# A change to a kernel

A Trainium2 kernel in raw Bass. Each change is traced through the code before it is run; then its result is given, and at the end why.

## The inputs

From the reference program:

~~~python
kernel_name = 'mk_adaln_attn_ffn_d1_seqx_r8_682e4a'
~~~

The reference program's inputs, by name, type and shape:

~~~text
x: float32 [4, 256, 256]
fside_BxSxS_0: float32 [4, 256, 256]
cond_512: float32 [4, 64]
L0_cond_w: float32 [256]
L0_cond_u: float32 [256]
L0_attn_w_qkv: float32 [768, 256]
L0_attn_b_qkv: float32 [768]
L0_attn_w_out: float32 [256, 256]
L0_attn_b_out: float32 [256]
L0_cond2_w: float32 [256]
L0_cond2_u: float32 [256]
L0_ffn_W_up: float32 [1024, 256]
L0_ffn_W_gate: float32 [1024, 256]
L0_ffn_W_down: float32 [256, 1024]
~~~

## The kernel

This version passes the check below. Parts that the changes do not touch are left out, as marked.

~~~python
import math
from contextlib import ExitStack
import concourse.bass as bass
from concourse import mybir
from concourse.alu_op_type import AluOpType as ALU
ACT = mybir.ActivationFunctionType
AX = mybir.AxisListType
F32 = mybir.dt.float32
F16 = mybir.dt.float16
BF16 = mybir.dt.bfloat16
P = 128
B, T, C = 4, 256, 256
TD = 64
H, HD = 16, 16
E = 1024
CT = C // P
QT = T // P
ET = E // P
EG = 2
NG = ET // EG
CW = CT * T
HP = H // 2
NJ = HP // CT
NT = 6
PAIR = 2 * HD
SOFTMAX_SCALE = HD ** -0.5
CLAMP = 30.0
EXP_CLAMP = math.exp(CLAMP)
DEN_MIN = 1e-8
QUANT_EPS = 1e-8
X_SCALE = 16.0
ROUND = 1.5 * 2 ** 23
MASKED = -1e30
STACK = 64
ROW_MAX = STACK - 1
HALF_ONES = 0x3C003C00
V_W, V_U, V_BQ, V_BK, V_BO, V_BV, V_COLS = 0, 4, 8, 10, 12, 14, 16
def build(nc, x_d, k_d, cond_d, vec_d, wqkv_d, wo_d, wup_d, wgate_d, wdown_d, out_d):
    with ExitStack() as ctx:
        def sb(name, shape, dt=F32):
            return ctx.enter_context(nc.sbuf_tensor(name, shape, dt))
        def sem(name):
            return ctx.enter_context(nc.semaphore(name))
# ... lines 44 to 93 left out
        hid = sb("hid", [P, 2, EG, T])
        hid_hi = sb("hid_hi", [P, 2, EG, T], F16)
        hid_lo = sb("hid_lo", [P, 2, EG, T], F16)
        wide = [ctx.enter_context(nc.psum_tensor(f"wide{i}", [P, 2, 512], F32)) for i in range(2)]
        attn_ps = ctx.enter_context(nc.psum_tensor("attn_ps", [P, QT, 512], F32))
        acc_ps = ctx.enter_context(nc.psum_tensor("acc_ps", [P, CT, T], F32))
        turn_ps = ctx.enter_context(nc.psum_tensor("turn_ps", [P, CT, T], F32))
# ... lines 101 to 114 left out
        fwd_done = [sem(f"fwd_done{c}") for c in range(2)]
        bwd_done = [sem(f"bwd_done{c}") for c in range(2)]
        fwd_extra = [sem(f"fwd_extra{c}") for c in range(2)]
        sum_done = [sem(f"sum_done{c}") for c in range(2)]
        den_done = [sem(f"den_done{c}") for c in range(2)]
        log_done = [sem(f"log_done{c}") for c in range(2)]
        rec_done = [sem(f"rec_done{c}") for c in range(2)]
        err_done = [sem(f"err_done{c}") for c in range(2)]
        recn_done = [sem(f"recn_done{c}") for c in range(2)]
        numsig_done, wkv1_done, wkv2_done = (sem(n) for n in ("numsig_done", "wkv1_done", "wkv2_done"))
        qk_done, hi_done, lo_done = ([sem(f"{n}_{side}") for side in "qk"] for n in ("proj_done", "hi_done", "lo_done"))
        v_proj_done, v_copied, stack_ones, stack_in, max_row_in = (
            sem(n) for n in ("v_proj_done", "v_copied", "stack_ones", "stack_in", "max_row_in"))
        score_done, max_done, max_turned, neg_done, score_t_done, prob_done, av_done = (
            sem(n) for n in ("score_done", "max_done", "max_turned", "neg_done", "score_t_done",
                             "prob_done", "av_done"))
        rowlog_done, rowrec_done, heads_t_done, proj_done, x1_done = (
            sem(n) for n in ("rowlog_done", "rowrec_done", "heads_t_done", "proj_done", "x1_done"))
        tanh1_done, x2_done, x2hi_done, x2lo_done = (
            sem(n) for n in ("tanh1_done", "x2_done", "x2hi_done", "x2lo_done"))
        abs_done, abs_total, bo_total, bo_done, scale_done, inv_done, scaled_done, round_done, tern_done = (
            sem(n) for n in ("abs_done", "abs_total", "bo_total", "bo_done", "scale_done", "inv_done",
                             "scaled_done", "round_done", "tern_done"))
        negx_exp, x_log, tanhx_done, silu_done = (
            sem(n) for n in ("negx_exp", "x_log", "tanhx_done", "silu_done"))
        ug_done, hid_done, hidhi_done, hidlo_done, down_done, y_done, y_out_in = (
            sem(n) for n in ("ug_done", "hid_done", "hidhi_done", "hidlo_done",
                             "down_done", "y_done", "y_out_in"))
        SPREAD = ((0, 0), (1, 0), (0, 1))
        def flat(ap):
            return ap.rearrange("p a b -> p (a b)")
        block = ctx.enter_context(nc.Block())
        @block.sync
        def _(sp):
            sp.dma_start(k_t[:, 0], k_d[:, 0]).then_inc(k_in0, 16)
            sp.dma_start(x_t[:, 0], x_d[:, 0]).then_inc(x_in0, 16)
            sp.dma_start(wqkv[:, :, :], wqkv_d).then_inc(wqkv_in, 16)
            sp.dma_start(k_t[:, 1:B], k_d[:, 1:B]).then_inc(k_in, 16)
            sp.dma_start(x_t[:, 1:B], x_d[:, 1:B]).then_inc(x_in, 16)
            for i, w_d in enumerate((wup_d, wgate_d, wdown_d)):
                sp.dma_start(w_raw[i][:, :], w_d).then_inc(w_in[i], 16)
            sp.dma_start(wo[:, :, :], wo_d).then_inc(wo_in, 16)
            sp.wait_ge(zeros_q, 2)
            for b in range(B):
                stack = stacks[b % 2]
                sp.wait_ge(stack_ones, b % 2 + 1)
                if b >= 2:
                    sp.wait_ge(score_t_done, NT * (b - 1))
                for side in (1, 0):
                    sp.wait_ge(hi_done[side], b + 1)
                    for r, parts in enumerate(SPREAD):
                        if parts[side] == 0:
                            sp.dma_start(stack[r::4, side, :, :], halves[:, side, 0, :, :]).then_inc(stack_in, 16)
                    sp.wait_ge(lo_done[side], b + 1)
                    for r, parts in enumerate(SPREAD):
                        if parts[side] == 1:
                            sp.dma_start(stack[r::4, side, :, :], halves[:, side, 1, :, :]).then_inc(stack_in, 16)
                sp.wait_ge(neg_done, b + 1)
                sp.dma_start(stack[ROW_MAX::STACK, 0, :, :], neg_max[:, :]).then_inc(max_row_in, 16)
                if b:
                    sp.wait_ge(y_done, b)
                    sp.dma_start(out_d[:, b - 1], x_t[:, b - 1]).then_inc(y_out_in, 16)
            sp.wait_ge(y_done, B)
            sp.dma_start(out_d[:, B - 1], x_t[:, B - 1]).then_inc(y_out_in, 16)
            sp.wait_ge(y_out_in, 16 * B)
        @block.gpsimd
        def _(pool):
            def values_of_keys(b):
                pool.wait_ge(ek_done, b + 1)
                nc.gpsimd.tensor_tensor(ek[b % 3][:, 0, :], ek[b % 3][:, 1, :], flat(k_t[:, b]),
                                        ALU.mult).then_inc(ekv_done, 1)
            def extra_products(c, b):
                pool.wait_ge(ex_done[c], b + 1)
                nc.gpsimd.tensor_tensor(extra[c][:, 0, :], extra[c][:, 1, :], flat(k_t[:, b]),
                                        ALU.mult).then_inc(prod_done[c], 1)
            def add_extra(c, b):
                pool.wait_ge(prod_done[c], b + 1)
                pool.wait_ge(fwd_done[c], 4 * b + 4)
                nc.gpsimd.tensor_tensor(fwd[c][:, :, :], fwd[c][:, :, :], extra[c][:, :, :],
                                        ALU.add).then_inc(fwd_extra[c], 1)
            def gate_first(b):
                pool.wait_ge(sigx_done, b + 1)
                pool.wait_ge(sum_done[0], b + 1)
                nc.gpsimd.tensor_tensor(fwd[0][:, 0, :], fwd[0][:, 0, :], sig_x[:, b],
                                        ALU.mult).then_inc(numsig_done, 1)
            def bound_weights(i):
                pool.wait_ge(scaled_done, i + 1)
                nc.gpsimd.tensor_scalar(w_raw[i][:, :], w_raw[i][:, :], ROUND + 1.0, ROUND - 1.0,
                                        ALU.min, ALU.max).then_inc(round_done, 1)
            def low_hidden(b, g):
                pool.wait_ge(hidhi_done, NG * b + g + 1)
                if g >= 2:
                    pool.wait_ge(down_done, NG * b + g - 1)
                nc.gpsimd.tensor_tensor(hid_lo[:, g % 2], hid[:, g % 2], hid_hi[:, g % 2],
                                        ALU.subtract).then_inc(hidlo_done, 1)
            nc.gpsimd.memset(identity[:, :], 0.0).then_inc(blank, 1)
            nc.gpsimd.memset(mask_qk[:, :], 0.0).then_inc(blank, 1)
            nc.gpsimd.memset(mask_kq[:, :], 0.0).then_inc(blank, 1)
            nc.gpsimd.memset(ones[:, :], 1.0).then_inc(ident_made, 1)
            for i in range(2):
                nc.gpsimd.memset(stacks[i][:, 0].bitcast(mybir.dt.uint32), 0).then_inc(zeros_q, 1)
                nc.gpsimd.memset(stacks[i][:, 1].bitcast(mybir.dt.uint32), HALF_ONES).then_inc(stack_ones, 1)
            for c in range(2):
# ... lines 218 to 221 left out
            nc.gpsimd.memset(ones_pad[:, PAIR:PAIR + HD], 0.0).then_inc(v_ones, 1)
            pool.wait_ge(blank, 3)
            nc.gpsimd.affine_select(out=identity[:, :], in_=identity[:, :], compare_op=ALU.not_equal, fill=1.0,
                                    base=0, pattern=[[-1, P]], channel_multiplier=1).then_inc(ident_made, 1)
            nc.gpsimd.affine_select(out=mask_qk[:, :], in_=mask_qk[:, :], compare_op=ALU.is_ge, fill=MASKED,
                                    base=0, pattern=[[-1, P]], channel_multiplier=1).then_inc(masks_made, 1)
            nc.gpsimd.affine_select(out=mask_kq[:, :], in_=mask_kq[:, :], compare_op=ALU.is_ge, fill=MASKED,
                                    base=0, pattern=[[1, P]], channel_multiplier=-1).then_inc(masks_made, 1)
            pool.wait_ge(ident_made, 2)
            nc.gpsimd.tensor_copy(identity_b[:, :], identity[:, :]).then_inc(ident_made, 1)
            pool.wait_ge(hi_done[1], 1)
            extra_products(1, 0)
            pool.wait_ge(hi_done[0], 1)
            values_of_keys(1)
            pool.wait_ge(score_done, 1)
            extra_products(0, 1)
            for i in range(3):
                bound_weights(i)
            values_of_keys(2)
            for b in range(1, B):
                more = b + 1 < B
                if more:
                    extra_products(0, b + 1)
                pool.wait_ge(x2lo_done, b)
                if more:
                    add_extra(0, b + 1)
                extra_products(1, b)
                low_hidden(b - 1, 0)
                if b + 2 < B:
                    values_of_keys(b + 2)
                low_hidden(b - 1, 1)
                low_hidden(b - 1, 2)
                if more:
                    gate_first(b + 1)
                low_hidden(b - 1, 3)
        @block.scalar
        def _(act):
            def log_and_exp():
                nc.scalar.preload_act_table_set("natural_log_exp_and_others")
            def key_exp(b):
                if b >= 3:
                    act.wait_ge(fwd_done[1], 4 * (b - 2))
                    act.wait_ge(bwd_done[1], 4 * (b - 2))
                nc.scalar.activation(ek[b % 3][:, 1, :], flat(k_t[:, b]), ACT.Exp).then_inc(ek_exp, 1)
            def extra_exp(c, b):
                if b:
                    act.wait_ge(fwd_extra[c], b)
# ... lines 269 to 273 left out
            def first_reciprocal(c, b):
                act.wait_ge(den_done[c], b + 1)
                nc.scalar.activation(rec[c][:, :], fwd[c][:, 1, :], ACT.Ln).then_inc(log_done[c], 1)
                act.wait_ge(log_done[c], b + 1)
                nc.scalar.activation(rec[c][:, :], rec[c][:, :], ACT.Exp, scale=-1.0).then_inc(rec_done[c], 1)
            def sigmoid_x(b):
                nc.scalar.activation(sig_x[:, b, :], flat(x_t[:, b]), ACT.Exp, scale=-1.0).then_inc(negx_exp, 1)
                act.wait_ge(negx_exp, b + 1)
                nc.scalar.activation(sig_x[:, b, :], sig_x[:, b, :], ACT.Ln, bias=1.0).then_inc(x_log, 1)
                act.wait_ge(x_log, b + 1)
                nc.scalar.activation(sig_x[:, b, :], sig_x[:, b, :], ACT.Exp, scale=-1.0).then_inc(sigx_done, 1)
            def sigmoid_x_by_tanh(b):
                nc.scalar.activation(sig_x[:, b, :], flat(x_t[:, b]), ACT.Tanh, scale=0.5).then_inc(tanhx_done, 1)
                act.wait_ge(tanhx_done, b - 1)
                nc.scalar.activation(sig_x[:, b, :], sig_x[:, b, :], ACT.Copy, scale=0.5,
                                     bias=0.5).then_inc(sigx_done, 1)
# ... lines 290 to 307 left out
            def minus_maxima(b):
                act.wait_ge(max_turned, b + 1)
                nc.scalar.activation(neg_max[:, :], turn_ps[0:H, 0, :], ACT.Copy, scale=-1.0).then_inc(neg_done, 1)
            def exp_probs(b, j):
                act.wait_ge(score_t_done, NT * b + j + 1)
                nc.scalar.activation(probs[:, j, :], flat(wide[j % 2][:, :, :]), ACT.Exp,
                                     scale=SOFTMAX_SCALE).then_inc(prob_done, 1)
            def row_reciprocals(b):
                act.wait_ge(av_done, b + 1)
                nc.scalar.activation(row_rec[:, :], attn_ps[:, 1, :], ACT.Ln).then_inc(rowlog_done, 1)
                act.wait_ge(rowlog_done, b + 1)
                nc.scalar.activation(row_rec[:, :], row_rec[:, :], ACT.Exp, scale=-1.0).then_inc(rowrec_done, 1)
            def tanh_x1(b):
                for ct in range(CT):
                    act.wait_ge(x1_done, 2 * b + ct + 1)
                    nc.scalar.activation(x2[:, ct * T:(ct + 1) * T], x_t[:, b, ct, :], ACT.Tanh,
                                         scale=0.5).then_inc(tanh1_done, 1)
            def silu_up(b, e):
                act.wait_ge(ug_done, ET * b + e + 1)
                if e >= 2:
                    act.wait_ge(hid_done, ET * b + e - 1)
                nc.scalar.activation(silu[:, e % 2], attn_ps[:, e % 2, 0:T], ACT.Silu,
                                     scale=up_scale[:, 0:1]).then_inc(silu_done, 1)
            def high_hidden(b, g):
                act.wait_ge(hid_done, ET * b + EG * (g + 1))
                if g >= 2:
                    act.wait_ge(down_done, NG * b + g - 1)
                nc.scalar.activation(hid_hi[:, g % 2], hid[:, g % 2], ACT.Copy).then_inc(hidhi_done, 1)
            act.dma_start(vec[:, :], vec_d).then_inc(vec_in, 16)
            act.dma_start(cond_b[:, :, :], cond_d.partition_broadcast(P)).then_inc(cond_in, 16)
# ... lines 338 to 366 left out
            def scale_weights(i):
                act.wait_ge(inv_done, 1)
                nc.scalar.activation(w_raw[i][:, :], w_raw[i][:, :], ACT.Copy,
                                     scale=w_inv[:, i:i + 1], bias=ROUND).then_inc(scaled_done, 1)
            def ternary_weights(i):
                act.wait_ge(round_done, i + 1)
                nc.scalar.activation(w_tern[i][:, :], w_raw[i][:, :], ACT.Copy, bias=-ROUND).then_inc(tern_done, 1)
            for b in range(B):
                more, f = b + 1 < B, b - 1
                if b:
                    if b > 1:
# ... lines 378 to 382 left out
                    nc.scalar.preload_act_table(ACT.Silu)
                    tanh_x1(f)
                    if more and b + 1 >= 2:
                        sigmoid_x_by_tanh(b + 1)
                    for e in range(ET):
                        silu_up(f, e)
                        if e % EG == 0 and e:
                            high_hidden(f, e // EG - 1)
                        if e == 5:
                            minus_maxima(b)
                    log_and_exp()
                    exp_probs(b, 0)
                    high_hidden(f, NG - 1)
                    exp_probs(b, 1)
                    if more:
                        first_reciprocal(0, b + 1)
                    exp_probs(b, 2)
                    exp_probs(b, 3)
                    if b + 2 < B:
                        extra_exp(0, b + 2)
                    exp_probs(b, 4)
                    if more:
                        high_halves(b + 1, 1)
                    exp_probs(b, 5)
                    if more:
                        high_halves(b + 1, 0)
                    first_reciprocal(1, b)
                else:
                    scale_weights(0)
                    key_exp(2)
# ... lines 413 to 426 left out
                    high_halves(1, 1)
                    high_halves(1, 0)
                    ternary_weights(2)
                    extra_exp(0, 2)
            f = B - 1
            row_reciprocals(f)
            nc.scalar.preload_act_table(ACT.Silu)
            tanh_x1(f)
            for e in range(ET):
                silu_up(f, e)
                if e % EG == 0 and e:
                    high_hidden(f, e // EG - 1)
            high_hidden(f, NG - 1)
        @block.vector
        def _(dve):
            def clamp_keys(b):
                dve.wait_ge(ek_exp, b + 1)
                nc.vector.tensor_scalar(ek[b % 3][:, 1, :], ek[b % 3][:, 1, :], EXP_CLAMP, None,
                                        ALU.min).then_inc(ek_done, 1)
            def clamp_extra(c, b):
                dve.wait_ge(ex_exp[c], b + 1)
                nc.vector.tensor_scalar(extra[c][:, 1, :], extra[c][:, 1, :], EXP_CLAMP, None,
                                        ALU.min).then_inc(ex_done[c], 1)
            def scan_ready(b, half):
                if half:
                    dve.wait_ge(ek_done, b + 1)
                else:
                    dve.wait_ge(ekv_done, b + 1)
            def forward(c, b, half):
                if b:
                    dve.wait_ge((wkv1_done, wkv2_done)[c], b)
                scan_ready(b, half)
                for ct in range(CT):
                    d = decay[:, 2 * c + ct, b, :].broadcast_to([P, T])
                    nc.vector.tensor_tensor_scan(fwd[c][:, half, ct * T:(ct + 1) * T], d,
                                                 ek[b % 3][:, half, ct * T:(ct + 1) * T], 0.0,
                                                 ALU.mult, ALU.add).then_inc(fwd_done[c], 1)
            def backward(c, b, half):
                if b:
                    dve.wait_ge(sum_done[c], b)
                scan_ready(b, half)
                for ct in range(CT):
                    d = decay[:, 2 * c + ct, b, :].broadcast_to([P, T - 1])
                    lo, hi = ct * T, (ct + 1) * T
                    after, at = slice(hi - 1, lo, -1), slice(hi - 2, lo - 1 if lo else None, -1)
                    nc.vector.tensor_tensor_scan(bwd[c][:, half, at], ek[b % 3][:, half, after], d, 0.0,
                                                 ALU.add, ALU.mult).then_inc(bwd_done[c], 1)
            def add_extra(c, b):
                dve.wait_ge(prod_done[c], b + 1)
                dve.wait_ge(fwd_done[c], 4 * b + 4)
                nc.vector.tensor_tensor(fwd[c][:, :, :], fwd[c][:, :, :], extra[c][:, :, :],
                                        ALU.add).then_inc(fwd_extra[c], 1)
            def sums(c, b):
                dve.wait_ge(fwd_extra[c], b + 1)
                dve.wait_ge(bwd_done[c], 4 * b + 4)
                nc.vector.tensor_tensor(fwd[c][:, :, :], fwd[c][:, :, :], bwd[c][:, :, :],
                                        ALU.add).then_inc(sum_done[c], 1)
            def bound_denominator(c, b):
                dve.wait_ge(sum_done[c], b + 1)
                nc.vector.tensor_scalar(fwd[c][:, 1, :], fwd[c][:, 1, :], DEN_MIN, None,
                                        ALU.max).then_inc(den_done[c], 1)
            def refine(c, b):
                dve.wait_ge(rec_done[c], b + 1)
                nc.vector.tensor_tensor(err[c][:, :], fwd[c][:, 1, :], rec[c][:, :],
                                        ALU.mult).then_inc(err_done[c], 1)
                dve.wait_ge(err_done[c], b + 1)
                nc.vector.scalar_tensor_tensor(err[c][:, :], err[c][:, :], 2.0, rec[c][:, :],
                                               ALU.subtract, ALU.mult).then_inc(recn_done[c], 1)
            def first_wkv(b):
                dve.wait_ge(recn_done[0], b + 1)
                dve.wait_ge(numsig_done, b + 1)
                if b:
                    dve.wait_ge(v_proj_done, b)
                nc.vector.scalar_tensor_tensor(flat(wkv1[:, :, :]), fwd[0][:, 0, :], gain[:, 0, b, :], err[0][:, :],
                                               ALU.mult, ALU.mult).then_inc(wkv1_done, 1)
            def second_wkv(b):
                dve.wait_ge(recn_done[1], b + 1)
                nc.vector.scalar_tensor_tensor(wkv2[:, b, :], fwd[1][:, 0, :], gain[:, 1, b, :], err[1][:, :],
                                               ALU.mult, ALU.mult).then_inc(wkv2_done, 1)
            def low_halves(b, side):
                bias, bank = ((V_BQ, acc_ps), (V_BK, turn_ps))[side]
                dve.wait_ge(hi_done[side], b + 1)
                if b:
                    dve.wait_ge(stack_in, 32 * len(SPREAD) * b)
                for ct in range(CT):
                    lo = nc.vector.scalar_tensor_tensor(
                        halves[:, side, 1, ct, :], bank[:, ct, :], vec[:, bias + ct:bias + ct + 1],
                        halves[:, side, 0, ct, :], ALU.add, ALU.subtract)
                lo.then_inc(lo_done[side], 1)
            def maxima(b, j):
                if j == 0 and b:
                    dve.wait_ge(max_turned, b)
                dve.wait_ge(score_done, NT * b + j + 1)
                if j < 2:
                    qt, pair0, per = 0, 4 * j, 4
                else:
                    qt, pair0, per = 1, 2 * (j - 2), 2
                out = row_max[:, qt, :].rearrange("p (a q) -> p a q", a=2)[:, :, pair0:pair0 + per]
                src = wide[j % 2][:, :, :].rearrange("p a (q k) -> p a q k", q=per)
                nc.vector.tensor_reduce(out, src, AX.X, ALU.max).then_inc(max_done, 1)
            def normalize(b):
                dve.wait_ge(rowrec_done, b + 1)
                nc.vector.tensor_tensor(flat(heads_t[:, :, :]), attn_ps[:, 0, :], row_rec[:, :],
                                        ALU.mult).then_inc(heads_t_done, 1)
            def residual(b):
                dve.wait_ge(proj_done, b + 1)
                for ct in range(CT):
                    nc.vector.scalar_tensor_tensor(x_t[:, b, ct, :], acc_ps[:, ct, :],
                                                   bo_v[:, ct:ct + 1], x_t[:, b, ct, :],
                                                   ALU.add, ALU.add).then_inc(x1_done, 1)
            def ffn_input(b):
                dve.wait_ge(wkv2_done, b + 1)
                for ct in range(CT):
                    part = slice(ct * T, (ct + 1) * T)
                    dve.wait_ge(tanh1_done, 2 * b + ct + 1)
                    nc.vector.scalar_tensor_tensor(x2_hi[:, ct, :], x2[:, part], 1.0, wkv2[:, b, part],
                                                   ALU.add, ALU.mult).then_inc(x2hi_done, 1)
                dve.wait_ge(x2hi_done, 2 * b + 2)
                nc.vector.scalar_tensor_tensor(x2[:, :], x2[:, :], 1.0, wkv2[:, b, :],
                                               ALU.add, ALU.mult).then_inc(x2_done, 1)
                dve.wait_ge(x2_done, b + 1)
                nc.vector.tensor_tensor(flat(x2_lo[:, :, :]), x2[:, :], flat(x2_hi[:, :, :]),
                                        ALU.subtract).then_inc(x2lo_done, 1)
            def gate(b, e):
                dve.wait_ge(silu_done, ET * b + e + 1)
                g = e // EG
                if g >= 2 and e % EG == 0:
                    dve.wait_ge(hidlo_done, NG * b + g - 1)
                nc.vector.tensor_tensor(hid[:, g % 2, e % EG], silu[:, e % 2], attn_ps[:, e % 2, T:2 * T],
                                        ALU.mult).then_inc(hid_done, 1)
            def finish(b):
                dve.wait_ge(down_done, NG * (b + 1))
                nc.vector.scalar_tensor_tensor(flat(x_t[:, b]), flat(acc_ps[:, :, :]), out_scale[:, 0:1],
                                               flat(x_t[:, b]), ALU.mult, ALU.add).then_inc(y_done, 1)
            def first_gate(b):
                for half in (1, 0):
                    forward(0, b, half)
                    backward(0, b, half)
                    dve.wait_ge(fwd_done[0], 4 * b + (2 if half else 4))
                    dve.wait_ge(prod_done[0], b + 1)
                    with_extra, summed = (den_extra, den_sum) if half else (fwd_extra[0], sum_done[0])
                    nc.vector.tensor_tensor(fwd[0][:, half, :], fwd[0][:, half, :], extra[0][:, half, :],
                                            ALU.add).then_inc(with_extra, 1)
                    dve.wait_ge(with_extra, b + 1)
                    dve.wait_ge(bwd_done[0], 4 * b + (2 if half else 4))
                    nc.vector.tensor_tensor(fwd[0][:, half, :], fwd[0][:, half, :], bwd[0][:, half, :],
                                            ALU.add).then_inc(summed, 1)
                    dve.wait_ge(summed, b + 1)
                    if half:
                        nc.vector.tensor_scalar(fwd[0][:, 1, :], fwd[0][:, 1, :], DEN_MIN, None,
                                                ALU.max).then_inc(den_done[0], 1)
                refine(0, b)
                dve.wait_ge(sigx_done, b + 1)
                nc.vector.tensor_tensor(fwd[0][:, 0, :], fwd[0][:, 0, :], sig_x[:, b],
                                        ALU.mult).then_inc(numsig_done, 1)
                first_wkv(b)
# ... lines 583 to 591 left out
            dve.wait_ge(expt_done, 1)
            nc.vector.tensor_scalar(exp_t[:, :], exp_t[:, :], 1.0, None, ALU.add).then_inc(tfsum_done, 1)
            dve.wait_ge(tfsum_done, 1)
            nc.vector.reciprocal(tf[:, :], exp_t[:, :]).then_inc(tf_done, 1)
# ... lines 596 to 607 left out
            dve.wait_ge(tails_zero, 2)
            first_gate(0)
            clamp_extra(1, 0)
            clamp_keys(1)
            for half in (1, 0):
                backward(1, 0, half)
            low_halves(0, 1)
            clamp_extra(0, 1)
            low_halves(0, 0)
            for half in (1, 0):
                forward(1, 0, half)
            for b in range(B):
                more, f = b + 1 < B, b - 1
                if b:
                    if b > 1:
                        normalize(f)
                        refine(1, f)
                        second_wkv(f)
                    residual(f)
                    clamp_extra(1, b)
                    ffn_input(f)
                    if b + 2 < B:
                        clamp_keys(b + 2)
                    if more:
                        forward(0, b + 1, 0)
                    maxima(b, 0)
                    gate(f, 0)
                    maxima(b, 1)
                    gate(f, 1)
                    if more:
                        backward(0, b + 1, 0)
                    maxima(b, 2)
                    gate(f, 2)
                    maxima(b, 3)
                    gate(f, 3)
                    maxima(b, 4)
                    gate(f, 4)
                    maxima(b, 5)
                    if more:
                        sums(0, b + 1)
                    gate(f, 5)
                    if more:
                        bound_denominator(0, b + 1)
                    gate(f, 6)
                    gate(f, 7)
                    backward(1, b, 1)
                    backward(1, b, 0)
                    forward(1, b, 1)
                    if more:
                        refine(0, b + 1)
                        first_wkv(b + 1)
                    forward(1, b, 0)
                    finish(f)
                    add_extra(1, b)
                    sums(1, b)
                    bound_denominator(1, b)
                    if more:
                        low_halves(b + 1, 1)
                    if b + 2 < B:
                        forward(0, b + 2, 1)
                    if more:
                        low_halves(b + 1, 0)
                    if b + 2 < B:
                        backward(0, b + 2, 1)
                        clamp_extra(0, b + 2)
                else:
# ... lines 674 to 677 left out
                    nc.vector.reciprocal(w_inv[:, :], w_scale[:, :]).then_inc(inv_done, 1)
                    nc.vector.tensor_scalar(up_scale[:, :], w_scale[:, 0:1], 1.0 / X_SCALE, None,
                                            ALU.mult).then_inc(scale_done, 1)
                    nc.vector.tensor_tensor(gd_scale[:, :], w_scale[:, 1:2], w_scale[:, 2:3],
                                            ALU.mult).then_inc(scale_done, 1)
                    dve.wait_ge(scale_done, 3)
                    nc.vector.tensor_scalar(out_scale[:, :], gd_scale[:, :], 1.0 / X_SCALE, None,
                                            ALU.mult).then_inc(scale_done, 1)
                    for j in range(NT):
                        maxima(0, j)
                        if j == 2:
                            clamp_keys(2)
                    dve.wait_ge(bo_total, 1)
                    nc.vector.tensor_tensor(bo_v[:, :], acc_ps[:, 1, 0:2], vec[:, V_BO:V_BO + 2],
                                            ALU.add).then_inc(bo_done, 1)
                    first_gate(1)
                    add_extra(1, 0)
                    sums(1, 0)
                    bound_denominator(1, 0)
                    dve.wait_ge(scale_done, 4)
                    dve.wait_ge(bo_done, 1)
                    forward(0, 2, 1)
                    backward(0, 2, 1)
                    normalize(0)
                    low_halves(1, 1)
                    refine(1, 0)
                    low_halves(1, 0)
                    second_wkv(0)
                    clamp_extra(0, 2)
            f = B - 1
            normalize(f)
            refine(1, f)
            second_wkv(f)
            residual(f)
            ffn_input(f)
            for g in range(NG):
                for e in range(EG):
                    gate(f, EG * g + e)
                    if e == 0 and g:
                        dve.wait_ge(hidhi_done, NG * f + g)
                        if g >= 3:
                            dve.wait_ge(down_done, NG * f + g - 2)
                        nc.vector.tensor_tensor(hid_lo[:, (g - 1) % 2], hid[:, (g - 1) % 2], hid_hi[:, (g - 1) % 2],
                                                ALU.subtract).then_inc(hidlo_done, 1)
            dve.wait_ge(hidhi_done, NG * B)
            dve.wait_ge(down_done, NG * f + 2)
            nc.vector.tensor_tensor(hid_lo[:, 1], hid[:, 1], hid_hi[:, 1], ALU.subtract).then_inc(hidlo_done, 1)
            finish(f)
        @block.tensor
        def _(pe):
            def queries_or_keys(b, side):
                bank = (acc_ps, turn_ps)[side]
                if side == 1:
                    pe.wait_ge(wkv1_done, b + 1)
                if side == 0 and b > 1:
                    pe.wait_ge(y_done, b - 1)
                if side == 0 and b == 1:
                    pe.wait_ge(bo_done, 1)
                if side == 1 and b:
                    pe.wait_ge(neg_done, b)
                for et in range(CT):
                    for dt in range(CT):
                        at = side * C + et * P
                        mm = nc.tensor.matmul(bank[:, et, :], wqkv[:, dt, at:at + P],
                                              wkv1[:, dt, :], start=(et == 0 and dt == 0),
                                              stop=(dt == CT - 1), skip_group_check=True)
                mm.then_inc(qk_done[side], 1)
            def values(b):
                if b:
                    pe.wait_ge(prob_done, NT * b)
                for kt in range(QT):
                    for dt in range(CT):
                        mm = nc.tensor.matmul(wide[1][:, 0, kt * C:(kt + 1) * C], wkv1[:, dt, kt * P:(kt + 1) * P],
                                              wqkv[:, dt, 2 * C:3 * C], start=(kt == 0 and dt == 0),
                                              stop=(dt == CT - 1), skip_group_check=True)
                mm.then_inc(v_proj_done, 1)
            def keep_busy(n, bank):
                for _ in range(n):
                    nc.tensor.matmul(bank, identity_b[:, :],
                                     mask_kq[:, :].unsqueeze(1).broadcast_to([P, 4, P]), start=True, stop=True)
            def up_gate(b, e):
                if e >= 2:
                    pe.wait_ge(hid_done, ET * b + e - 1)
                for x, half in enumerate((x2_hi, x2_lo)):
                    if e == 0 and x == 1:
                        pe.wait_ge(x2lo_done, b + 1)
                    for dt in range(CT):
                        if e == 0 and x == 0:
                            pe.wait_ge(x2hi_done, 2 * b + dt + 1)
                        for w in range(2):
                            at = dt * E + e * P
                            mm = nc.tensor.matmul(attn_ps[:, e % 2, w * T:(w + 1) * T],
                                                  w_tern[w][:, at:at + P], half[:, dt, :],
                                                  start=(w == 0 and dt == 0 and x == 0),
                                                  stop=(dt == CT - 1 and x == 1), skip_group_check=True)
                mm.then_inc(ug_done, 1)
            def down(b, g, halves=2):
                parts = ((hid_hi, hidhi_done), (hid_lo, hidlo_done))
                for half, done in parts if halves == 2 else parts[halves:halves + 1]:
                    pe.wait_ge(done, NG * b + g + 1)
                    for e in range(EG):
                        for dt in range(CT):
                            at = (EG * g + e) * C + dt * P
                            first = g == 0 and e == 0 and dt == 0 and half is hid_hi
                            mm = nc.tensor.matmul(acc_ps[:, dt, :], w_tern[2][:, at:at + P],
                                                  half[:, g % 2, e, :], start=first,
                                                  stop=(g == NG - 1 and e == EG - 1 and half is hid_lo),
                                                  skip_group_check=True)
                if halves:
                    mm.then_inc(down_done, 1)
            def rows(b, side, a, pair, n, lo, hi):
                return stacks[b % 2][STACK * a:STACK * a + n, side, pair, lo:hi]
            def scores(b, j):
                if j == 0:
                    pe.wait_ge(stack_in, 32 * len(SPREAD) * (b + 1))
                if j == 1:
                    pe.wait_ge(v_copied, b + 1)
                if j >= 2:
                    pe.wait_ge(max_done, NT * b + j - 1)
                pair0, per, width = (4 * j, 4, P) if j < 2 else (2 * (j - 2), 2, T)
                q0 = 0 if j < 2 else P
                tile = wide[j % 2][:, :, :].rearrange("p a (q k) -> p a q k", q=per)
                for a in range(2):
                    nc.tensor.matmul(tile[:, a, :, width - P:width], identity_b[:, :],
                                     mask_qk[:, :].unsqueeze(1).broadcast_to([P, per, P]),
                                     start=True, stop=False, skip_group_check=True)
                for i in range(per):
                    for a in range(2):
                        mm = nc.tensor.matmul(tile[:, a, i, :], rows(b, 0, a, pair0 + i, ROW_MAX, q0, q0 + P),
                                              rows(b, 1, a, pair0 + i, ROW_MAX, 0, width),
                                              start=False, stop=True, skip_group_check=True)
                mm.then_inc(score_done, 1)
            def turn_maxima(b):
                pe.wait_ge(max_done, NT * b + NT)
                for qt in range(QT):
                    mm = nc.tensor.transpose(turn_ps[0:H, 0, qt * P:(qt + 1) * P], row_max[:, qt, :],
                                             identity[:, :])
                mm.then_inc(max_turned, 1)
            def score_t(b, j):
                pair0, per, k0, width = (2 * j, 2, 0, T) if j < 4 else (4 * (j - 4), 4, P, P)
                if j == 0:
                    pe.wait_ge(max_row_in, 16 * (b + 1))
                if j >= 2:
                    pe.wait_ge(prob_done, NT * b + j - 1)
                tile = wide[j % 2][:, :, :].rearrange("p a (s q) -> p a s q", s=per)
                for a in range(2):
                    nc.tensor.matmul(tile[:, a, :, 0:P], identity_b[:, :],
                                     mask_kq[:, :].unsqueeze(1).broadcast_to([P, per, P]),
                                     start=True, stop=False, skip_group_check=True)
                for i in range(per):
                    for a in range(2):
                        mm = nc.tensor.matmul(tile[:, a, i, :],
                                              rows(b, 1, a, pair0 + i, STACK, k0, k0 + P),
                                              rows(b, 0, a, pair0 + i, STACK, T - width, T),
                                              start=False, stop=True, skip_group_check=True)
                mm.then_inc(score_t_done, 1)
            def weigh(b, j):
                if j == 0:
                    pe.wait_ge(v_copied, b + 1)
                    if b:
                        pe.wait_ge(hid_done, ET * b)
                pe.wait_ge(prob_done, NT * b + j + 1)
                per, kt, q0 = (2, 0, 0) if j < 4 else (4, 1, P)
                prob = probs[:, j, :].rearrange("p (a s q) -> p a s q", a=2, s=per)
                for first in range(0, 2 * per, 4):
                    for what in range(2):
                        for i in range(first, first + 4):
                            h = (4 * j if j < 4 else 8 * (j - 4)) + i
                            lo, ct, second = 32 * (i % 4), h // 8, h // 4 % 2
                            at = PAIR * h + HD * (1 - second)
                            left = (v_pad[:, kt, at:at + PAIR] if what == 0
                                    else ones_pad[:, HD * (1 - second):HD * (1 - second) + PAIR])
                            mm = nc.tensor.matmul(attn_ps[lo:lo + 32, what, ct * T + q0:(ct + 1) * T], left,
                                                  prob[:, i % 2, i // 2, :], start=(j == 0),
                                                  stop=(second == 1 and (j >= 4 or q0 == 0)),
                                                  skip_group_check=True)
                if j == NT - 1:
                    mm.then_inc(av_done, 1)
            def project(b):
                pe.wait_ge(heads_t_done, b + 1)
                if b + 1 < B:
                    pe.wait_ge(lo_done[0], b + 2)
                for et in range(CT):
                    for dt in range(CT):
                        mm = nc.tensor.matmul(acc_ps[:, et, :], wo[:, dt, et * P:(et + 1) * P], heads_t[:, dt, :],
                                              start=(et == 0 and dt == 0), stop=(dt == CT - 1),
                                              skip_group_check=True)
                mm.then_inc(proj_done, 1)
            pe.wait_ge(ident_made, 1)
            pe.wait_ge(den_done[0], 1)
# ... lines 868 to 871 left out
            queries_or_keys(0, 0)
            values(0)
            pe.wait_ge(ident_made, 3)
            pe.wait_ge(masks_made, 2)
            pe.wait_ge(v_ones, 3)
            for b in range(B):
                more, f = b + 1 < B, b - 1
                if b:
                    values(b)
                    project(f)
                    scores(b, 0)
                    scores(b, 1)
                    up_gate(f, 0)
                    up_gate(f, 1)
                    scores(b, 2)
                    up_gate(f, 2)
                    scores(b, 3)
                    up_gate(f, 3)
                    scores(b, 4)
                    up_gate(f, 4)
                    scores(b, 5)
                    down(f, 0)
                    up_gate(f, 5)
                    turn_maxima(b)
                    up_gate(f, 6)
                    down(f, 1)
                    up_gate(f, 7)
                    down(f, 2, 0)
                else:
# ... lines 901 to 911 left out
                    for et in range(CT):
                        for dt in range(CT):
                            mm = nc.tensor.matmul(acc_ps[:, 1, et:et + 1], wo[:, dt, et * P:(et + 1) * P],
                                                  vec[:, V_BV + dt:V_BV + dt + 1], start=(dt == 0),
                                                  stop=(dt == CT - 1), skip_group_check=True)
                    mm.then_inc(bo_total, 1)
                    keep_busy(5, attn_ps[:, 1, :])
                    for j in range(NT):
                        score_t(0, j)
                        if j >= 1:
                            weigh(0, j - 1)
                    weigh(0, NT - 1)
                    queries_or_keys(1, 1)
                    queries_or_keys(1, 0)
                    pe.wait_ge(tern_done, 3)
                    continue
                score_t(b, 0)
                score_t(b, 1)
                down(f, 2, 1)
                score_t(b, 2)
                weigh(b, 0)
                down(f, 3)
                score_t(b, 3)
                weigh(b, 1)
                score_t(b, 4)
                weigh(b, 2)
                if more:
                    queries_or_keys(b + 1, 1)
                score_t(b, 5)
                weigh(b, 3)
                if more:
                    queries_or_keys(b + 1, 0)
                weigh(b, 4)
                weigh(b, 5)
            f = B - 1
            keep_busy(9, wide[1][:, 1, :])
            project(f)
            keep_busy(9, wide[1][:, 1, :])
            for e in range(ET):
                up_gate(f, e)
                if e in (5, 7):
                    down(f, e // EG - 2)
            down(f, NG - 2)
            down(f, NG - 1)
def kernel(x, fside_BxSxS_0, cond_512, L0_cond_w, L0_cond_u, L0_attn_w_qkv, L0_attn_b_qkv, L0_attn_w_out,
           L0_attn_b_out, L0_cond2_w, L0_cond2_u, L0_ffn_W_up, L0_ffn_W_gate, L0_ffn_W_down):
    import numpy as np
    import concourse.bacc as bacc
    from concourse.bass_utils import run_bass_kernel_spmd
    def tiles_first(a):
        a = np.asarray(a)
        return np.ascontiguousarray(a.reshape(a.shape[0] // P, P, -1).transpose(1, 0, 2))
    def tokens(a):
        return np.ascontiguousarray(np.asarray(a).reshape(B, T, CT, P).transpose(3, 0, 2, 1))
# ... lines 966 to 984 left out
    aps = [nc.dram_tensor(n, a.shape, mybir.dt.from_np(a.dtype), kind="ExternalInput").ap()
           for n, a in arrays.items()]
    out = nc.dram_tensor("out_d", (P, B, CT, T), F32, kind="ExternalOutput").ap()
# ... lines 988 to 992 left out
~~~

## The check

Each version is built for the chip and then run in the instruction-level simulator with its race detector on. The run must end, and the outputs must be finite and agree with the reference within bounds. A version can fail by a data race, a semaphore race, a deadlock, NaN or inf, wrong values, a read of memory that it has not written, or a refusal by the build. The simulator fills memory that was never written with NaN and refuses most reads of bytes that still belong to an earlier tile. The race detector takes semaphore waits and drains, with what follows from them, as order. Queue order serves between TensorE's matmuls and transposes, except in the row-tile case below; on another engine it does not order a compute instruction's write after an earlier compute instruction's read, whatever the distance. It also counts as data races, when nothing orders them, two engines on one PSUM bank and 32-partition quadrant, reads included; two matmuls from different row tiles of one tiling mode into one bank and quadrant; and two Pool instructions in which different Q7 cores both read or both write the same 16 partitions, the cores being counted from each operand's start partition. A wait on an engine's compute instruction covers its earlier compute instructions. Most reads of SBUF or PSUM bytes last written under another tensor's name are refused, padding included.

## Change 1, to the kernel above

~~~diff
--- before.py
+++ after.py
@@ -241,10 +241,13 @@
             for b in range(1, B):
                 more = b + 1 < B
                 if more:
+                    if b == 1:
+                        pool.wait_ge(x2lo_done, b)
+                    pool.wait_ge(fwd_done[0], 4 * b + 8)
                     extra_products(0, b + 1)
-                pool.wait_ge(x2lo_done, b)
-                if more:
                     add_extra(0, b + 1)
+                else:
+                    pool.wait_ge(x2lo_done, b)
                 extra_products(1, b)
                 low_hidden(b - 1, 0)
                 if b + 2 < B:
@@ -253,7 +256,6 @@
                 low_hidden(b - 1, 2)
                 if more:
                     gate_first(b + 1)
-                low_hidden(b - 1, 3)
         @block.scalar
         def _(act):
             def log_and_exp():
@@ -392,7 +394,6 @@
                             minus_maxima(b)
                     log_and_exp()
                     exp_probs(b, 0)
-                    high_hidden(f, NG - 1)
                     exp_probs(b, 1)
                     if more:
                         first_reciprocal(0, b + 1)
@@ -436,7 +437,6 @@
                 silu_up(f, e)
                 if e % EG == 0 and e:
                     high_hidden(f, e // EG - 1)
-            high_hidden(f, NG - 1)
         @block.vector
         def _(dve):
             def clamp_keys(b):
@@ -554,6 +554,12 @@
                     dve.wait_ge(hidlo_done, NG * b + g - 1)
                 nc.vector.tensor_tensor(hid[:, g % 2, e % EG], silu[:, e % 2], attn_ps[:, e % 2, T:2 * T],
                                         ALU.mult).then_inc(hid_done, 1)
+            def last_halves(b):
+                dve.wait_ge(hid_done, ET * (b + 1))
+                dve.wait_ge(down_done, NG * b + 2)
+                nc.vector.tensor_copy(hid_hi[:, 1], hid[:, 1]).then_inc(hidhi_done, 1)
+                dve.wait_ge(hidhi_done, NG * (b + 1))
+                nc.vector.tensor_tensor(hid_lo[:, 1], hid[:, 1], hid_hi[:, 1], ALU.subtract).then_inc(hidlo_done, 1)
             def finish(b):
                 dve.wait_ge(down_done, NG * (b + 1))
                 nc.vector.scalar_tensor_tensor(flat(x_t[:, b]), flat(acc_ps[:, :, :]), out_scale[:, 0:1],
@@ -628,14 +634,12 @@
                     ffn_input(f)
                     if b + 2 < B:
                         clamp_keys(b + 2)
-                    if more:
+                    if more and b > 1:
                         forward(0, b + 1, 0)
                     maxima(b, 0)
                     gate(f, 0)
                     maxima(b, 1)
                     gate(f, 1)
-                    if more:
-                        backward(0, b + 1, 0)
                     maxima(b, 2)
                     gate(f, 2)
                     maxima(b, 3)
@@ -643,13 +647,16 @@
                     maxima(b, 4)
                     gate(f, 4)
                     maxima(b, 5)
+                    gate(f, 5)
+                    if more:
+                        backward(0, b + 1, 0)
+                    gate(f, 6)
                     if more:
                         sums(0, b + 1)
-                    gate(f, 5)
+                    gate(f, 7)
+                    last_halves(f)
                     if more:
                         bound_denominator(0, b + 1)
-                    gate(f, 6)
-                    gate(f, 7)
                     backward(1, b, 1)
                     backward(1, b, 0)
                     forward(1, b, 1)
@@ -687,10 +694,10 @@
                         maxima(0, j)
                         if j == 2:
                             clamp_keys(2)
+                    first_gate(1)
                     dve.wait_ge(bo_total, 1)
                     nc.vector.tensor_tensor(bo_v[:, :], acc_ps[:, 1, 0:2], vec[:, V_BO:V_BO + 2],
                                             ALU.add).then_inc(bo_done, 1)
-                    first_gate(1)
                     add_extra(1, 0)
                     sums(1, 0)
                     bound_denominator(1, 0)
@@ -700,8 +707,9 @@
                     backward(0, 2, 1)
                     normalize(0)
                     low_halves(1, 1)
+                    forward(0, 2, 0)
+                    low_halves(1, 0)
                     refine(1, 0)
-                    low_halves(1, 0)
                     second_wkv(0)
                     clamp_extra(0, 2)
             f = B - 1
@@ -719,9 +727,7 @@
                             dve.wait_ge(down_done, NG * f + g - 2)
                         nc.vector.tensor_tensor(hid_lo[:, (g - 1) % 2], hid[:, (g - 1) % 2], hid_hi[:, (g - 1) % 2],
                                                 ALU.subtract).then_inc(hidlo_done, 1)
-            dve.wait_ge(hidhi_done, NG * B)
-            dve.wait_ge(down_done, NG * f + 2)
-            nc.vector.tensor_tensor(hid_lo[:, 1], hid[:, 1], hid_hi[:, 1], ALU.subtract).then_inc(hidlo_done, 1)
+            last_halves(f)
             finish(f)
         @block.tensor
         def _(pe):
@@ -755,10 +761,14 @@
                 for _ in range(n):
                     nc.tensor.matmul(bank, identity_b[:, :],
                                      mask_kq[:, :].unsqueeze(1).broadcast_to([P, 4, P]), start=True, stop=True)
-            def up_gate(b, e):
+            def up_gate(b, e, part=None):
                 if e >= 2:
                     pe.wait_ge(hid_done, ET * b + e - 1)
+                if b == 0 and e == 0:
+                    pe.wait_ge(tern_done, 2)
                 for x, half in enumerate((x2_hi, x2_lo)):
+                    if part not in (None, x):
+                        continue
                     if e == 0 and x == 1:
                         pe.wait_ge(x2lo_done, b + 1)
                     for dt in range(CT):
@@ -770,9 +780,12 @@
                                                   w_tern[w][:, at:at + P], half[:, dt, :],
                                                   start=(w == 0 and dt == 0 and x == 0),
                                                   stop=(dt == CT - 1 and x == 1), skip_group_check=True)
-                mm.then_inc(ug_done, 1)
+                if part != 0:
+                    mm.then_inc(ug_done, 1)
             def down(b, g, halves=2):
                 parts = ((hid_hi, hidhi_done), (hid_lo, hidlo_done))
+                if b == 0 and g == 0:
+                    pe.wait_ge(tern_done, 3)
                 for half, done in parts if halves == 2 else parts[halves:halves + 1]:
                     pe.wait_ge(done, NG * b + g + 1)
                     for e in range(EG):
@@ -881,8 +894,9 @@
                     project(f)
                     scores(b, 0)
                     scores(b, 1)
-                    up_gate(f, 0)
-                    up_gate(f, 1)
+                    for part in range(2):
+                        up_gate(f, 0, part)
+                        up_gate(f, 1, part)
                     scores(b, 2)
                     up_gate(f, 2)
                     scores(b, 3)
@@ -923,7 +937,6 @@
                     weigh(0, NT - 1)
                     queries_or_keys(1, 1)
                     queries_or_keys(1, 0)
-                    pe.wait_ge(tern_done, 3)
                     continue
                 score_t(b, 0)
                 score_t(b, 1)
@@ -947,7 +960,10 @@
             keep_busy(9, wide[1][:, 1, :])
             project(f)
             keep_busy(9, wide[1][:, 1, :])
-            for e in range(ET):
+            for part in range(2):
+                up_gate(f, 0, part)
+                up_gate(f, 1, part)
+            for e in range(2, ET):
                 up_gate(f, e)
                 if e in (5, 7):
                     down(f, e // EG - 2)
~~~

### Trace

1. Hunks, in order.
- Pool loop: `x2lo_done` wait only at b=1 and b=3; new `fwd_done[0] >= 4*b+8`; `add_extra(0,b+1)` directly after `extra_products(0,b+1)`; `low_hidden(b-1,3)` removed.
- ACT: both `high_hidden(f, NG-1)` calls removed (`hid_hi[:,1]`, `hidhi_done`).
- DVE: new `last_halves` writes `hid_hi[:,1]` and `hid_lo[:,1]`, and increments `hidhi_done` and `hidlo_done`.
- DVE loop: `forward(0,2,0)` moves into b=0; `backward(0,b+1,0)` and `sums` move among the gates, `bound_denominator` behind them; `last_halves(f)` follows `gate(f,7)`.
- DVE b=0: `first_gate(1)` before the `bo_total` wait; `refine(1,0)` after `low_halves(1,0)`. Tail: `last_halves(f)`.
- PE: `up_gate` gets `part`, and e=0,1 are interleaved; the `tern_done` wait is split between `up_gate(0,0)` and `down(0,0)`.

2. Pool, b=1. Can `fwd_done[0] >= 12` be met? `first_gate(0)` and `first_gate(1)` give 8, `forward(0,2,1)` gives 10, and the moved `forward(0,2,0)` gives 12, all by the end of DVE b=0. At b=2 the wait is 16: `forward(0,3,1)` ends b=1 and `forward(0,3,0)` stands in b=2, since `more and b > 1` holds. That last one needs `ekv_done >= 4`, which `values_of_keys(3)` supplies in Pool b=1. No cycle.

3. Moved `forward(0,2,0)`: it needs `ekv_done >= 3`, so Pool must pass `bound_weights(2)`, which needs `scaled_done >= 3`. Most of that ACT stretch is left out, but `low_halves(1,1)` precedes this forward and waits `hi_done[1] >= 2`. ACT's `high_halves(1,1)` comes after the omitted part, and the printed lines after it contain no `scale_weights`. The scaling is therefore already past. Overwriting `fwd[0][:,0]` is guarded by `wkv1_done >= 2`.

4. Write-after-read on `extra[0][:,0]`: at b=2 Pool rewrites what its own `add_extra(0,2)` read. `ex_done[0] >= 4` comes from `clamp_extra(0,3)`, after `ex_exp[0]`, and `extra_exp` waits `fwd_extra[0] >= 3`, which is that add. Ordered. For `extra[1]`, `clamp_extra(1,b)` follows DVE's `add_extra(1,b-1)`. Dropping `x2lo_done` at b=2 exposes nothing here.

5. `sums(0,2)` needs `fwd_extra[0] >= 3` and `bwd_done[0] >= 12`. Pool's add needs `x2lo_done >= 1`, from `ffn_input(0)`, `prod_done[0]` and fwd 12, all earlier than DVE's sums. `backward(0,2,0)` stands just before `gate(0,6)`, with `sum_done[0] >= 2` met. Between the forward and the sums no DVE instruction touches `fwd[0]`.

6. `bo_v` after `first_gate(1)`: bank `acc_ps` is next written by `queries_or_keys(1,0)`, behind `bo_done >= 1`. PE's `queries_or_keys(1,1)` already needed `wkv1_done >= 2`. `low_halves(1,0)` before `refine(1,0)` needs ACT's `high_halves(1,0)`, whose projection follows `bo_done`. The printed ACT waits do not ask for `refine`. PE lines 901 to 911 and ACT lines 413 to 426 are left out and not judged.

7. Interleaved `up_gate`: e=0 uses bank `attn_ps[:,0]`, e=1 uses `attn_ps[:,1]`. The Trainium skill's PSUM page confines a start's clearing to one bank, so e=1's start cannot clear e=0's bits. Only x=0, w=0, dt=0 starts, and part 1 accumulates. `ug_done` is skipped for part 0 and incremented for e=0, then e=1. `x2lo_done` is waited in part 1 of e=0, before e=1's part 1. Old readers of `attn_ps` are covered by `heads_t_done` in `project`. `tern_done` 2 covers tables 0 and 1, and 3 covers table 2.

8. `last_halves`, memory. Copy into `hid_hi[:,1]`: PE's read in `down(f,1)` is covered by `down_done >= 4f+2`; Pool's read in `low_hidden(f,1)` by the wait `hidlo_done >= 4f+2` in `gate(f,6)`. The subtract waits for the copy through `hidhi_done >= 4f+4`. In the loop trips `down(f,1)` stands before `up_gate(f,7)` on PE, so there is no hang there. The operands are SBUF, with fp32 copied to fp16, legal on DVE.

9. `hidhi_done` now has two producers, ACT for g=0..2 and DVE for g=3. Can DVE's increment come before ACT's for g=2? `gate(f,7)` waits `silu_done >= 8f+8`, and ACT issues `high_hidden(f,2)` at e=6 before `silu_up(f,7)`. A wait on an engine's compute instruction covers its earlier compute instructions, so ACT's third increment is ordered first. Closed.

10. The same question for `hidlo_done`, with f=0: Pool's `low_hidden(0,2)` should give 3, and DVE's `last_halves(0)` should give 4. PE's `down(0,2,1)` waits `hidlo_done >= 3` and reads `hid_lo[:,0]`. What orders Pool's g=2 subtract before DVE's g=3 subtract?
- `gate(0,6)` waits `hidlo_done >= 2`, which is g=1.
- `down_done >= 2` carries only `down(0,1)`, again `hidlo_done` 2.
- `hid_done >= 8` is DVE's own; `silu_done` carries ACT's `high_hidden(0,2)`, not Pool's reader of it.
- `sums(0,2)` waits `fwd_extra[0]`, from Pool's add, which precedes `low_hidden(0,0)`.
- `numsig_done` from `gate_first(2)`, after `low_hidden(0,2)`, is waited only in `first_wkv(2)`, after `last_halves`.
Nothing orders them. From value 2, either increment can produce 3.

11. Consequence: if DVE's subtract completes first, PE passes `>= 3` while Pool may still be writing `hid_lo[:,0]`. The removed Pool `low_hidden(b-1,3)` had kept all `hidlo_done` increments of these trips on one engine. The middle trip f=1 (6, then 7 and 8) and f=2 (10, then 11 and 12) repeat it. PE's own wait for 3 comes after `down(0,2,0)` and two `score_t` calls, and DVE's subtract does not wait for it, so it separates nothing. In the tail DVE makes all four halves itself, so f=3 is clean.

12. Reuse across batches: `finish(f)` waits `down_done >= 4f+4`, behind `hidlo_done >= 4f+4`, which needs both increments. Later gates on `hid[:,0]` and later writes of `hid_hi` and `hid_lo` are therefore ordered.

13. Weighing: no hang, bad operand or unwritten read appears. The fault is one wait, `hidlo_done >= 4f+3`, that unordered Pool and DVE increments can meet, first for f=0. The possible data race on `hid_lo[:,0]` is its consequence, and values might well be right on the timed schedule. The expected report is a semaphore race.

Verdict before the run: it fails with a semaphore race (chance of passing: 7 in 100).

### Result

The version failed with a semaphore race.

~~~text
SemaphoreRace: DVE (I-836) increments semaphore 203:hidlo_done from 3 to 4 and is not ordered after PE (I-1559)'s wait for it >= 3, which can be met by Pool (I-187) (incremented it to 3) and also by this update: on hardware the wait may pass after either.
~~~

## Trying a fix

Steps 10 and 11 found this: PE's wait `hidlo_done >= 3` counts Pool's `low_hidden(0, 2)`, while the DVE update from 3 to 4 in `last_halves(0)` is ordered after neither. DVE must wait for value `NG * b + 3` before its subtract.

~~~diff
--- before.py
+++ after.py
@@ -560,4 +560,5 @@
                 nc.vector.tensor_copy(hid_hi[:, 1], hid[:, 1]).then_inc(hidhi_done, 1)
                 dve.wait_ge(hidhi_done, NG * (b + 1))
+                dve.wait_ge(hidlo_done, NG * b + 3)
                 nc.vector.tensor_tensor(hid_lo[:, 1], hid[:, 1], hid_hi[:, 1], ALU.subtract).then_inc(hidlo_done, 1)
             def finish(b):
~~~

The new wait needs Pool's third increment, so DVE's fourth follows every increment that PE's wait counts, in all three loop trips. Pool's path to `low_hidden(f, 2)` needs only earlier DVE clamps, `ffn_input` and gates, plus PE's `down(f, 0)`; `gate_first` comes later, so no cycle appears. In the tail, DVE's own third subtract meets the count. A second race hidden by the first report, perhaps in left-out lines, is the remaining risk. Chance of passing: 88 in 100.

The patched version passed the check.

The run confirms that `hidlo_done` no longer races and that the patched version ends with right values; it was not run on a chip. The patch cures the fault. It also orders DVE's last subtract after Pool's third, though in the loop trips the two write different halves of `hid_lo`; a semaphore of its own for g = 3, with the counts on `hidlo_done` adjusted, would not need that order. The forecast's "needs only" is false: Pool also waits for `fwd_done[0] >= 4b+8` at b = 1 and 2, and for ACT's `hidhi_done`.

## Why change 1 failed

The rule comes from the message: an increment that could also meet a wait must be ordered after it, or after the increments that the wait counted. Before change 1, Pool made all four `hidlo_done` increments of each loop batch, in its own order. DVE took over only in the last batch, after `finish(2)` had followed Pool's 12.

A chip could be harmed (not run). The Trainium skill's architecture page has engines run in parallel, ordered only by semaphores, so PE could read `hid_lo[:, 0]` before Pool finishes it.

The trace in hindsight. The forecast before the first run was right. Step 10 decided it: it listed the waits before DVE's fourth subtract and found none that carries Pool's third. Step 9's closure of `hidhi_done` holds through `silu_done >= 8f+8`. The recount gives `fwd_done[0]` 12 and 16, and for `hidlo_done` 6, then 7 and 8, and 10, then 11 and 12. Steps 3 and 6 rest partly on left-out lines; the patched version keeps that placement and passes.

To carry over. When one of several increments of a counting semaphore moves to another engine, check each wait on that semaphore: every increment that the wait did not count and that could also meet it must be ordered after the wait, or after the increments that it counted. A wait on the input of the old engine's work, here ACT's copy, does not show that this work is done.
